# A change to a kernel

A Trainium2 kernel in raw Bass for eight cores. Each change is traced through the code before it is run; then its result is given, and at the end why.

## The inputs

From the reference program:

~~~python
kernel_name = 'mk_sandwich_d1_jaxref_1024_a1d1f6'
def setup_inputs(seed: int = 0):
    np.random.seed(seed)
    _w = jnp.asarray
    def _L0_attn_setup():
        import math
        import jax, jax.numpy as jnp
        import numpy as np
        B, T, E, H, L = (2, 2048, 1024, 16, 1024)
        key = jax.random.key(seed)
        ks = jax.random.split(key, 11)
        w = lambda k, shape: jax.random.normal(k, shape, jnp.float32) * 0.02
        return {'x': jax.random.normal(ks[0], (B, T, E), jnp.float32), 'Wq': w(ks[1], (E, E)), 'bq': jnp.zeros((E,), jnp.float32), 'Wk': w(ks[2], (E, E)), 'bk': jnp.zeros((E,), jnp.float32), 'Wv': w(ks[3], (E, E)), 'bv': jnp.zeros((E,), jnp.float32), 'Wl': w(ks[4], (E, L)), 'bl': jnp.zeros((L,), jnp.float32), 'Wo': w(ks[5], (L, E)), 'bo': jnp.zeros((E,), jnp.float32)}
    _L0_attn_in = _L0_attn_setup()
    def _L0_ffn_setup():
        import jax, jax.numpy as jnp
        import numpy as np
        B, S, D = (8, 4096, 1024)
        E, R, K = (6, 16, 2)
        key = jax.random.key(seed)
        ks = jax.random.split(key, 9)
        sc = 0.02
        return {'x': jax.random.normal(ks[0], (B, S, D), jnp.float32), 'base_W': jax.random.normal(ks[1], (D, D), jnp.float32) * sc, 'base_b': jax.random.normal(ks[2], (D,), jnp.float32) * sc, 'shared_A': jax.random.normal(ks[3], (R, D), jnp.float32) * sc, 'shared_B': jax.random.normal(ks[4], (D, R), jnp.float32) * sc, 'routed_A': jax.random.normal(ks[5], (E, R, D), jnp.float32) * sc, 'routed_B': jax.random.normal(ks[6], (E, D, R), jnp.float32) * sc, 'router_W': jax.random.normal(ks[7], (E, D), jnp.float32) * sc, 'router_b': jax.random.normal(ks[8], (E,), jnp.float32) * sc}
    _L0_ffn_in = _L0_ffn_setup()
    _d = {
        "L0_attn_x": _L0_attn_in["x"],
        "L0_attn_Wq": _L0_attn_in["Wq"],
        "L0_attn_bq": _L0_attn_in["bq"],
        "L0_attn_Wk": _L0_attn_in["Wk"],
        "L0_attn_bk": _L0_attn_in["bk"],
        "L0_attn_Wv": _L0_attn_in["Wv"],
        "L0_attn_bv": _L0_attn_in["bv"],
        "L0_attn_Wl": _L0_attn_in["Wl"],
        "L0_attn_bl": _L0_attn_in["bl"],
        "L0_attn_Wo": _L0_attn_in["Wo"],
        "L0_attn_bo": _L0_attn_in["bo"],
        "L0_ffn_base_W": _L0_ffn_in["base_W"],
        "L0_ffn_base_b": _L0_ffn_in["base_b"],
        "L0_ffn_shared_A": _L0_ffn_in["shared_A"],
        "L0_ffn_shared_B": _L0_ffn_in["shared_B"],
        "L0_ffn_routed_A": _L0_ffn_in["routed_A"],
        "L0_ffn_routed_B": _L0_ffn_in["routed_B"],
        "L0_ffn_router_W": _L0_ffn_in["router_W"],
        "L0_ffn_router_b": _L0_ffn_in["router_b"],
    }
    _x0 = _d["L0_attn_x"]
    _d["L0_attn_x"] = jax.random.normal(jax.random.fold_in(jax.random.key(seed), 1), (16, 2048, 1024), dtype=_x0.dtype)
    del _x0
    return _d
~~~

## The kernel

This version passes the check below. Parts that the changes do not touch are left out, as marked.

~~~python
import numpy as np
import ml_dtypes
from contextlib import ExitStack
import concourse.bass as bass
import concourse.mybir as mybir
from concourse.bass_utils import run_bass_kernel_spmd
F32 = mybir.dt.float32
BF16 = mybir.dt.bfloat16
U32 = mybir.dt.uint32
AF = mybir.ActivationFunctionType
ALU = mybir.AluOpType
NSEQ = 2
T = 2048
D = 1024
NCH = 8
SLT = 512
# ... lines 17 to 20 left out
class Prog:
    def __init__(self, nc, ctx):
        self.nc, self.ctx = nc, ctx
        self.q = {e: [] for e in "TVSGY"}
        self.sem = {e: self.new("s" + e) for e in "TVSGY"}
        self.seen = {e: {} for e in "TVSGY"}
    def new(self, name):
        return [self.ctx.enter_context(self.nc.semaphore(name)), 0]
    def wait(self, e, *toks):
        for tok in toks:
            if tok is None:
                continue
            if isinstance(tok, list):
                self.wait(e, *tok)
                continue
            sem, val = tok
            key = id(sem)
            if self.seen[e].get(key, 0) < val:
                self.seen[e][key] = val
                self.q[e].append(lambda eng, h=sem[0], v=val: eng.wait_ge(h, v))
    def op(self, e, fn, *toks):
        self.wait(e, *toks)
        sem = self.sem[e]
        sem[1] += 1
        self.q[e].append(lambda eng, fn=fn, h=sem[0]: fn(eng).then_inc(h, 1))
        return (sem, sem[1])
    def run(self, e, fn):
        self.q[e].append(fn)
    def dma(self, e, sem, out, in_, *toks):
        self.wait(e, *toks)
# ... lines 51 to 56 stand in the diff
    dw = {n: nc.dram_tensor(n, [D, D], F32, kind="ExternalInput").ap()
          for n in ("wq", "wkT", "wvT", "wl", "wo", "bwT")}
    dastk = nc.dram_tensor("astk", [D, NA], F32, kind="ExternalInput").ap()
    dbstk = nc.dram_tensor("bstk", [112, D], F32, kind="ExternalInput").ap()
    dbcols = nc.dram_tensor("bcols", [128, 32], F32, kind="ExternalInput").ap()
    drows = nc.dram_tensor("rows", [2, D], F32, kind="ExternalInput").ap()
    dsm = nc.dram_tensor("small", [128, 16], F32, kind="ExternalInput").ap()
    didb = nc.dram_tensor("identbf", [128, 128], BF16, kind="ExternalInput").ap()
    dout = nc.dram_tensor("out", [NSEQ, T, D], F32, kind="ExternalOutput").ap()
    q_scr = nc.dram_tensor("q_scr", [4, 128, NCH, SLT], BF16, kind="Internal").ap()
    k_scr = nc.dram_tensor("k_scr", [NCH, 128, T], BF16, kind="Internal").ap()
    u_scr = nc.dram_tensor("u_scr", [NSEQ, 16, 128, D], BF16, kind="Internal").ap()
    v_scr = nc.dram_tensor("v_scr", [NCH, 128, 16, 130], BF16, kind="Internal").ap()
    with ExitStack() as ctx:
        P = Prog(nc, ctx)
        base = (nc.sbuf_base + 31) // 32 * 32
        ctx.enter_context(nc.sbuf_tensor("slab", [128, 212480], mybir.dt.uint8))
        def at(name, off, shape, dt):
            return nc.alloc_sbuf_tensor_at(name, [128] + shape, dt, offset=base + off)
        wq_sb = at("wq_sb", 0, [NCH, D], BF16)
        wkl_sb = at("wkl_sb", 16384, [NCH, D], BF16)
        wvl_sb = at("wvl_sb", 32768, [NCH, D], BF16)
        k_sb = at("k_sb", 49152, [NCH, T], BF16)
        wkT_sb = at("wkT_sb", 65536, [NCH, D], BF16)
        v_sb = at("v_sb", 81920, [NCH, VJ], BF16)
        wvT_sb = at("wvT_sb", 98560, [NCH, D], BF16)
        X0 = 115200
        xfm = [at("xfm%d" % i, X0 + 8192 * i, [NCH, SLT], BF16) for i in range(4)]
        X1 = 147968
        wl_sb = at("wl_sb", X1, [NCH, D], BF16)
        q0_sb = [at("q0_sb%d" % i, 164352 + 4096 * i, [T], BF16) for i in range(2)]
        p_sb = [at("p_sb%d" % i, 172544 + 2048 * i, [1024], BF16) for i in range(4)]
        xst = [at("xst%d" % i, 180736 + 4096 * i, [D], F32) for i in range(3)]
        xn = [at("xn%d" % i, 193024 + 2048 * i, [D], BF16) for i in range(2)]
        xst += [at("xst%d" % (3 + i), 168448 + 4096 * i, [D], F32) for i in range(3)]
        xn += [at("xn%d" % (2 + i), 197120 + 2048 * i, [D], BF16) for i in range(2)]
        kq = [at("kq%d" % i, 197120 + 1024 * i, [SLT], BF16) for i in range(4)]
        vout = [at("vout%d" % i, 201216 + 1056 * i, [4, 130], BF16) for i in range(4)]
        u0 = [at("u0_%d" % i, 205440 + 512 * i, [2, 128], BF16) for i in range(4)]
        xfm += [at("xfm%d" % (4 + i), X1 + 8192 * i, [NCH, SLT], BF16) for i in range(2)]
        u_sb = [at("u_sb%d" % i, X0 + 4096 * i, [2, D], BF16) for i in range(2)]
# ... lines 98 to 110 stand in the diff
        tail = {"off": 207488}
        def sm(name, shape, dt):
            off = tail["off"]
            size = int(np.prod(shape)) * (2 if dt == BF16 else 4)
            tail["off"] = off + (size + 31) // 32 * 32
            assert tail["off"] <= 212480
            return at(name, off, shape, dt)
        bv_off = tail["off"]
        bvlb = sm("bvlb", [NCH, 128], BF16)
        identb = sm("identb", [128], BF16)
# ... lines 121 to 127 left out
        hs = [at("hs%d" % i, bv_off + 480 * i, [120], F32) for i in range(2)]
        hm = [at("hm%d" % i, bv_off + 960 + 256 * i, [128], BF16) for i in range(2)]
        hT = [at("hT%d" % i, bv_off + 1472 + 256 * i, [128], BF16) for i in range(2)]
# ... lines 131 to 140 left out
        bfree = {i: None for i in range(8)}
# ... lines 142 to 147 left out
            return b
        qc = P.new("qc")
        qw = {n: P.new("q_" + n) for n in ("wq0", "wq1", "wvTa", "wvTb", "wo", "bw", "fk", "fr", "fy")}
        qrow = [P.new("qrow%d" % i) for i in range(NCH)]
        qx = [P.new("qx%d" % i) for i in range(6)]
        qkq = [P.new("qkq%d" % i) for i in range(4)]
        qvo = [P.new("qvo%d" % i) for i in range(4)]
        qql = [P.new("qql%d" % i) for i in range(2)]
        qkl = [P.new("qkl%d" % i) for i in range(NCH)]
# ... lines 157 to 163 stand in the diff
            c_tok = P.dma("Y", qc, dst[:], src)
        rbias, iota, chalf = small[:, 0:6], small[:, 6:12], small[:, 12:13]
        def wsrc(name, lo=0, hi=D):
            return dw[name].rearrange("(k p) o -> p k o", p=128)[:, :, lo:hi]
        w_tok = {}
        def load_half(n, dst, src, h):
            w_tok["%s%d" % (n, h)] = P.dma("G", qw["%s%d" % (n, h)], dst[:, :, h * 512:(h + 1) * 512],
                                           wsrc(src, h * 512, (h + 1) * 512))
        w_row = []
        for k in range(NCH):
            P.dma("G", qrow[k], wkT_sb[:, k, :], dw["wkT"][k * 128:(k + 1) * 128, :])
            w_row.append(P.dma("G", qrow[k], wl_sb[:, k, :], dw["wl"][k * 128:(k + 1) * 128, :]))
        w_tok["bkv"] = P.dma("G", qw["fk"], bkvb[:], dbcols[:, 8:24])
        for i, n in enumerate(("wvTa", "wvTb")):
            w_tok[n] = P.dma("G", qw[n], wvT_sb[:, 4 * i:4 * i + 4, :],
# ... lines 179 to 181 left out
        state = {"evn": 0, "p0": True}
        def ev_eng():
            if not state["p0"]:
                return "V"
            state["evn"] += 1
            return "V" if state["evn"] % 2 else "S"
        def ev_bias(e, out, ps, col, scale, *toks):
            if e == "V":
                return P.op("V", lambda v: v.tensor_scalar(out, ps, col, scale, ALU.add, ALU.mult), *toks)
            if scale == 1.0:
                return P.op("S", lambda s: s.activation(out, ps, AF.Identity, bias=col, scale=1.0), *toks)
            return P.op("V", lambda v: v.tensor_scalar(out, ps, col, scale, ALU.add, ALU.mult), *toks)
        def ev_copy(e, out, ps, *toks):
            if e == "V":
                return P.op("V", lambda v: v.tensor_copy(out, ps), *toks)
            return P.op("S", lambda s: s.activation(out, ps, AF.Copy), *toks)
        def ln_stats(kind, slot, half, src, *toks):
            s6 = st[kind][slot][:, 6 * half:6 * half + 6]
            return P.op("V", lambda v: v.bn_stats(s6, src), *toks)
        def ln_aggr(kind, slot, *toks):
            o, i = st[kind][slot][:, 12:14], st[kind][slot][:, 0:12]
            return P.op("V", lambda v: v.bn_aggr(o, i), *toks)
        def ln_rstd(kind, slot, tok):
            s_, r_ = st[kind][slot], rs[kind][slot]
            a = P.op("G", lambda g: g.tensor_scalar(r_[:, 0:1], s_[:, 13:14], EPS, None, ALU.add), tok)
# ... lines 207 to 209 left out
        def ln_apply(e, kind, slot, out, src, *toks):
            r_ = rs[kind][slot]
            if e == "S":
                return P.op("S", lambda a: a.activation(out, src, AF.Identity, bias=r_[:, 2:3], scale=r_[:, 1:2]),
                            *toks)
            return P.op("G", lambda g: g.tensor_scalar(out, src, r_[:, 1:2], r_[:, 2:3], ALU.mult, ALU.add), *toks)
        xload = {"n": 0, "free": [None] * 6}
        def load_x(seq, t, *toks):
            slot = xload["n"] % (6 if state["p0"] else 3)
            xload["n"] += 1
            return slot, P.dma("Y", qx[slot], xst[slot][:], dx[seq, t * 128:(t + 1) * 128, :],
                               xload["free"][slot], *toks)
        xn_free = [None] * 4
        xn_slot = {}
        xfm_free = [None] * 6
        ln_n = {"a": 0}
        xn_tok = {}
        xq = {}
        def pre_x(seq, t):
            xq[seq, t] = load_x(seq, t, w_tok["wvTa"] if (seq, t) == (0, 0) else None)
        def ln_in(seq, t):
            slot, xt = xq[seq, t]
            n = ln_n["a"]
            ln_n["a"] += 1
            ring4, xs = n % 4, n % (4 if state["p0"] else 2)
            xn_slot[n] = xs
            a0 = ln_stats("a", ring4, 0, xst[slot][:, 0:512], xt, xn_tok.get(n - 4))
            a1 = ln_stats("a", ring4, 1, xst[slot][:, 512:1024])
            ag = ln_aggr("a", ring4, a1)
            rt = ln_rstd("a", ring4, ag)
            tok = ln_apply("S" if state["p0"] else "G", "a", ring4, xn[xs][:], xst[slot][:], rt, xn_free[xs])
            xload["free"][slot] = tok
            xn_tok[n] = tok
# ... lines 243 to 248 stand in the diff
            def mm(t):
                for c in range(NCH):
                    r = t.transpose(pb[:, c * 128:(c + 1) * 128], xn[xs][:, c * 128:(c + 1) * 128], identb[:])
                return r
            tt_ = P.op("T", mm, xn_tok[n], bfree[b], c_tok)
            xn_free[xs] = tt_
            e = ev_eng()
            ev = ev_copy(e, xfm[f][:, :, tt * 128:(tt + 1) * 128],
                         pb.rearrange("p (c t) -> p c t", c=NCH), tt_, xfm_free[f])
            bfree[b] = ev
            xfm_tok.setdefault(f, {})[tt] = ev
# ... lines 260 to 268 left out
        def q_group(seq, sl, f, mo):
            def evict(pa, tok):
                if seq == 0:
# ... lines 272 to 277 left out
                kq_free[s] = P.dma("Y", qkq[s], q_scr[sl, :, mo, :], kq[s][:], ev)
                q_store.setdefault(sl, []).append(kq_free[s])
                return ev
            def gate():
                return [xfm_tok[f][i] for i in range(4)] + [w_tok["wq%d" % (mo // 4)]]
            return late_group(SLT, lambda k: wq_sb[:, k, mo * 128:(mo + 1) * 128],
                              lambda k: xfm[f][:, k, :], NCH, evict, gate)
        def late_group(out_cols, lhs, rhs, nk, evict, gate, parts=None, gate2=None, big=True):
# ... lines 286 to 288 left out
            def part(i):
# ... lines 290 to 294 left out
                def mm(t):
# ... lines 296 to 298 left out
                if i == 0:
                    P.wait("T", gate(), bfree[b])
                if i == parts - 1 and gate2 is not None:
                    P.wait("T", gate2())
                if i < parts - 1:
                    P.run("T", mm)
                else:
                    bfree[b] = evict(bank(b), P.op("T", mm))
            return [(step * out_cols / 512.0, (lambda i=i: part(i)), None) for i in range(parts)]
        def k_group(seq, sl, f, mo):
            def evict(pa, tok):
                if seq == 0:
# ... lines 311 to 315 left out
                if mo in kv_last:
                    ev = ev_bias("V", k_sb[:, mo, sl * SLT:(sl + 1) * SLT], pa, bklc[:, mo:mo + 1], 1.0, tok,
                                 kv_last[mo], w_tok["bkl%d" % (mo // 4)])
                    k1_tok.setdefault(mo, []).append(ev)
# ... lines 320 to 323 left out
                kq_free[s] = P.dma("Y", qkq[s], k_scr[mo, :, sl * SLT:(sl + 1) * SLT], kq[s][:], ev)
                k_store.setdefault(mo, []).append((sl, kq_free[s]))
                return ev
            return late_group(SLT, lambda k: wkl_sb[:, k, mo * 128:(mo + 1) * 128],
                              lambda k: xfm[f][:, k, :], NCH, evict,
                              lambda: [xfm_tok[f][i] for i in range(4)] + [w_tok["wkl%d" % (mo // 4)]])
# ... lines 330 to 332 left out
        def v0_group(sl, j):
            box = {}
            def part(i):
# ... lines 336 to 339 left out
                tt, k0 = i // 2, (i % 2) * 4
                def mm(t):
                    for k in range(k0, k0 + 4):
                        r = t.matmul(pa[:, tt * 128:(tt + 1) * 128], xfm[sl][:, k, tt * 128:(tt + 1) * 128],
                                     wvl_sb[:, k, j * 128:(j + 1) * 128], start=(k == 0), stop=(k == NCH - 1))
                    return r
                if i == 0:
                    P.wait("T", [xfm_tok[sl][x] for x in range(4)], w_tok["wvl%d" % (j // 4)], bfree[b])
                if i < 7:
                    P.run("T", mm)
                    return
                tok = P.op("T", mm)
                dst = v_sb[:, j, sl * 520:(sl + 1) * 520].rearrange("p (a c) -> p a c", c=65)[:, :, 0:64]
                v_ev[sl, j] = ev_copy(ev_eng(), dst, pa.rearrange("p (a c) -> p a c", c=64), tok,
# ... lines 354 to 356 left out
        def v_group(sl, f, tt, jh):
            t = sl * 4 + tt
            def evict(pa, tok):
                src = pa.rearrange("p (j h c) -> p j h c", j=4, h=2)
# ... lines 361 to 385 left out
        def pe_done():
            return (P.sem["T"], P.sem["T"][1])
        ln_of = {}
# ... lines 389 to 408 left out
        def fold_first():
            toks = []
            for k in range(NCH):
                def mm(t, k=k, lo=0, hi=NCH):
# ... lines 413 to 416 left out
                P.wait("T", w_row[k])
                if k < NCH - 1:
                    P.run("T", mm)
                else:
                    for i in range(NCH):
                        toks.append(P.op("T", lambda t, i=i: mm(t, NCH - 1, i, i + 1)))
            for i in range(NCH):
                bfree[i] = ev_copy(ev_eng(), wkl_sb[:, i, 0:512], bank(i), toks[i])
                w_tok.setdefault("wkl0", []).append(bfree[i])
        def fold_bias(n, h):
# ... lines 427 to 429 left out
            def mm(t):
# ... lines 431 to 436 left out
            tok = P.op("T", mm, w_row, w_tok["bkv"], bfree[b])
            o = c0 + 4 * h
            ev = P.op("V", lambda v: v.tensor_tensor(bklc[:, o:o + 4], pa[:, 0:4],
                                                     bcols[:, 24 + 4 * h:28 + 4 * h], ALU.add), tok, c_tok)
            bfree[b] = ev
            w_tok["b%sl%d" % (n, h)] = ev
        def tile0(t):
            ln0(t + 2)
            tr_in(ln_of[0, t], t // 4, t % 4)
# ... lines 446 to 466 left out
        state["p0"] = False
        p0_free = [xload["free"][3:6]]
        for i in range(4):
            kq_free[i] = xn_free[2 + i // 2]
        filler = []
        due = {}
        clock = {"m": 0}
        NSTEP = NSEQ * 8 * 8 * 8
        NM = NSTEP // 2
        state["tail"] = False
        def later(dm, fn):
            if state["tail"]:
                fn()
            else:
                due.setdefault(clock["m"] + dm, []).append(fn)
        def add(fn, cost=0.0, ready=None):
            filler.append((cost, fn, ready))
        mark = {}
        def done_at(name):
            mark[name] = clock["m"]
        def past(name, dm):
            return lambda: state["tail"] or name in mark and clock["m"] >= mark[name] + dm
        def held(group, ready):
            return [(group[0][0], group[0][1], ready)] + group[1:]
        def in1_ln(t):
            ln_of[1, t] = ln_in(1, t)
            if t + 3 < 16:
                pre_x(1, t + 3)
        def fold_end():
            tok = pe_done()
            xfm_free[4] = xfm_free[5] = tok
# ... lines 498 to 502 left out
        def head_pair(j):
            out = []
            for sl in range(4):
                out += k_group(0, sl, sl, j) if j > 0 else []
                if j == 0:
                    out += q_group(0, sl, sl, 0) if sl > 0 else []
                    continue
                if j == 2:
                    out += within(q_group(0, sl, sl, j), first[sl])
                    if sl < 2:
                        out.append((0.0, lambda sl=sl: in1_ln(sl + 2), None))
                else:
                    out += q_group(0, sl, sl, j)
                out += v0_group(sl, j)
# ... lines 517 to 523 stand in the diff
            f = 4 + sl % 2
            qs = [q_group(1, sl, f, mo) for mo in range(NCH)]
            if sl == 3:
                qs.append([(0.0, lambda: load_late("wo"), None)])
            qs += [k_group(1, sl, f, mo) for mo in range(NCH)]
            if sl == 3:
                qs.append([(0.0, lambda: load_late("bw"), None)])
            qs += [v_group(sl, f, tt, jh) for tt in range(4) for jh in range(2)]
            if sl < 3:
# ... lines 533 to 539 stand in the diff
            ones.append([(0.0, lambda f=f: xfm_free.__setitem__(f, pe_done()), None)])
        need = {}
        fold_end()
        for t in range(3):
            add(lambda t=t: pre_x(1, t))
        filler += head_pair(0)
        hp = head_pair(1)
        filler += hp[:60]
        for i in range(2):
            add(lambda i=i: in1_ln(i))
# ... lines 550 to 553 left out
        for j in range(2, 8):
            filler += head_pair(j)
            need[j] = len(filler)
            if j == 7:
                add(lambda: x0_end())
# ... lines 559 to 564 left out
            load_q(0)
            load_q(1)
        def load_late(which):
            if which == "wo":
                w_tok["wo"] = P.dma("G", qw["wo"], wo_sb[:], wsrc("wo"), pe_done(), fdone["x0"])
                w_tok["astk"] = P.dma("G", qw["fr"], astk[:], dastk.rearrange("(k p) o -> p k o", p=128))
                w_tok["astk"] = P.dma("G", qw["fr"], bstk[0:112, :], dbstk)
            else:
                w_tok["bw"] = P.dma("G", qw["bw"], bw_sb[:], wsrc("bwT"), pe_done())
# ... lines 574 to 580 stand in the diff
        z_out, z_half = {}, []
        fb_tok = {}
        def ffn_begin():
            fb_tok["a1"] = [pe_done()] + [v for v in kq_free if v] + [v for v in vo_free if v]
            t1 = P.dma("S", qw["fy"], bo_t[:], bcast_row(drows, 0), fb_tok["a1"])
            t2 = P.dma("S", qw["fy"], bb_t[:], bcast_row(drows, 1), fb_tok["a1"])
            fb_tok["rows"] = t2
            for i in range(2):
                P.op("V", lambda v, i=i: v.memset(lg[i][:, 6:8], -1e30))
                w_tok["lgpad"] = P.op("V", lambda v, i=i: v.memset(gt[i][:, 22:24], -1.0))
        def bcast_row(d, i):
            return d[i:i + 1, :].to_broadcast([128, D])
        bo_evs = []
        def bo_quanta():
            out = []
            for h in range(2):
                def evict(pa, tok, h=h):
                    ev = P.op("V", lambda v: v.tensor_tensor(bo_t[:, h * 512:(h + 1) * 512], pa,
                                                             bo_t[:, h * 512:(h + 1) * 512], ALU.add),
                              tok, fb_tok["rows"])
                    bo_evs.append(ev)
                    return ev
                out += late_group(512, lambda k: bvlb[:, k, :], lambda k, h=h: wo_sb[:, k, h * 512:(h + 1) * 512],
                                  NCH, evict, lambda: [w_tok["bvlb"], w_tok["wo"]])
# ... lines 605 to 639 stand in the diff
        def norm_add(n, kind, out, x, ag, done, *toks):
            rt = ln_rstd(kind, n % 4, ag)
            if n < NT - 1:
                yt = ln_apply("G", kind, n % 4, out[:], out[:], rt)
                done(P.op("G", lambda g: g.tensor_tensor(out[:], out[:], x[:], ALU.add), yt, *toks), None)
                return
            def half(i):
                o, r = out[:, i * 512:(i + 1) * 512], x[:, i * 512:(i + 1) * 512]
                yt = ln_apply("S", kind, n % 4, o, o, rt)
                adds.append(lambda: done(P.op("V", lambda v: v.tensor_tensor(o, o, r, ALU.add), yt, *toks), i))
            half(0)
            half(1)
        def flush():
# ... lines 653 to 659 stand in the diff
                          tok, bo_evs, x2_free[xs] if h == 0 else None, fb_tok["a1"])
                a = ln_stats("z", n % 4, h, o, ev)
                if h == 1:
                    u_free[s] = tok
                    ag = ln_aggr("z", n % 4, a)
                    slot, xt = res[n]
                    def done(tok2, half):
                        z_out[n] = xload["free"][slot] = tok2
                        if half is not None:
                            z_half.append(tok2)
                    norm_add(n, "z", x2[xs], xst[slot], ag, done, xt)
                    done_at(("z", n))
                return ev
            return late_group(512, lambda k: ut[s][:, k, :], lambda k: wo_sb[:, k, h * 512:(h + 1) * 512],
                              NCH, evict, lambda: [ut_tok[n], w_tok["wo"]])
        xn3_free = [None, None]
        xn3_tok = {}
        def ln3(n):
            xs, s = n % 4, n % 2
            done_at(("x", n))
            ln_stats("x", n % 4, 0, x2[xs][:, 0:512], z_half[0] if n == NT - 1 else z_out[n])
            a = ln_stats("x", n % 4, 1, x2[xs][:, 512:1024], z_out[n])
            ag = ln_aggr("x", n % 4, a)
            rt = ln_rstd("x", n % 4, ag)
            xn3_tok[n] = ln_apply("S" if n == NT - 1 else "G", "x", n % 4, xn3[s][:], x2[xs][:], rt, xn3_free[s],
                                  fb_tok["a1"])
        x3_free = [None, None]
# ... lines 687 to 692 stand in the diff
                for c in range(NCH):
                    r = t.transpose(pb[:, c * 128:(c + 1) * 128], xn3[s][:, c * 128:(c + 1) * 128], identb[:])
                return r
            tok = P.op("T", mm, xn3_tok[n], bfree[b])
            xn3_free[s] = tok
            done_at(("t", n))
            x3_tok[n] = ev_copy("V", x3fm[s][:], pb.rearrange("p (c t) -> p c t", c=NCH), tok, x3_free[s],
                                fb_tok["a1"])
            bfree[b] = x3_tok[n]
        hm_tok, hm_done = {}, {}
        def h_group(n):
            s = n % 2
            def evict(pa, tok):
                ev = P.op("V", lambda v: v.tensor_copy(hs[s][:, 0:NA], pa[:, 0:NA]), tok)
                g_, i_ = gt[s], gi[s]
                t0 = P.op("V", lambda v: v.tensor_tensor(lg[s][:, 0:6], hs[s][:, 112:118], rbias, ALU.add),
                          ev, w_tok["lgpad"])
                t1 = P.op("V", lambda v: v.max(g_[:, 0:8], lg[s][:]), t0)
                t2 = P.op("V", lambda v: v.tensor_scalar(g_[:, 8:9], g_[:, 0:1], -1.0, None, ALU.mult), t1)
                def exps():
                    hm_tok[n] = P.op("S", lambda a: a.activation(
                        g_[:, 16:22], lg[s][:, 0:6], AF.Exp, bias=g_[:, 8:9], scale=1.0, accum_out=g_[:, 9:10]), t2)
                    done_at(("e", n))
                later(2, exps)
                return ev
            return late_group(NA, lambda k: x3fm[s][:, k, :], lambda k: astk[:, k, :], NCH, evict,
                              lambda: [x3_tok[n], w_tok["astk"]], parts=1, big=False)
        gate_mid = {}
        def gate_a(n):
# ... lines 722 to 724 left out
            a = P.op("V", lambda v: v.tensor_tensor(g_[:, 12:13], g_[:, 24:25], g_[:, 25:26], ALU.add), m)
            P.op("V", lambda v: v.max_index(i_[:], g_[:, 24:32], g_[:, 16:24]))
            b = P.op("V", lambda v: v.scalar_tensor_tensor(g_[:, 13:14], g_[:, 9:10], 1e-6, g_[:, 12:13],
                                                           ALU.mult, ALU.add), a)
            P.op("V", lambda v: v.reciprocal(g_[:, 46:47], g_[:, 13:14]), b)
            gate_mid[n] = P.op("V", lambda v: v.tensor_copy(g_[:, 14:16], i_[:, 0:2]))
            done_at(("ga", n))
        def gate_b(n):
            s = n % 2
            g_ = gt[s]
            P.op("V", lambda v: v.tensor_scalar(g_[:, 32:38], iota, g_[:, 14:15], g_[:, 24:25],
                                                ALU.is_equal, ALU.mult), gate_mid[n])
            d = P.op("V", lambda v: v.tensor_scalar(g_[:, 40:46], iota, g_[:, 15:16], g_[:, 25:26],
                                                    ALU.is_equal, ALU.mult))
            P.op("V", lambda v: v.tensor_copy(hm[s][:, 0:16], hs[s][:, 0:16]), hT_free[s])
            e = P.op("V", lambda v: v.tensor_tensor(g_[:, 32:38], g_[:, 32:38], g_[:, 40:46], ALU.add), d)
            w = P.op("V", lambda v: v.tensor_scalar(g_[:, 32:38], g_[:, 32:38], g_[:, 46:47], None, ALU.mult), e)
            hm_done[n] = P.op("V", lambda v: v.tensor_tensor(
                hm[s][:, 16:112].rearrange("p (e r) -> p e r", e=6),
                hs[s][:, 16:112].rearrange("p (e r) -> p e r", e=6),
                g_[:, 32:38].unsqueeze(2).to_broadcast([128, 6, 16]), ALU.mult), w)
            done_at(("gb", n))
# ... lines 747 to 749 left out
        def tr_h(n):
            s = n % 2
            b = next_bank()
            pb = bank(b).bitcast(BF16)
            tok = P.op("T", lambda t: t.transpose(pb[0:112, 0:128], hm[s][:, 0:112], identb[:]),
                       hm_done[n], bfree[b])
            hT_free[s] = tok
            done_at(("h", n))
            hT_tok[n] = ev_copy("V", hT[s][0:112, :], pb[0:112, 0:128], tok, y_done.get(n - 2))
            bfree[b] = hT_tok[n]
        y_done = {}
        last_out = []
        def y_group(n, h):
            s, xs, ys = n % 2, n % 4, n % 2
            seq, t = tile_of(n)
            def lhs(k):
                return x3fm[s][:, k, :] if k < NCH else hT[s][0:112, :]
            def rhs(k):
                return bw_sb[:, k, h * 512:(h + 1) * 512] if k < NCH else bstk[0:112, h * 512:(h + 1) * 512]
            def evict(pa, tok):
                o = y_sb[ys][:, h * 512:(h + 1) * 512]
                ev = P.op("V", lambda v: v.tensor_tensor(o, pa, bb_t[:, h * 512:(h + 1) * 512], ALU.add),
                          tok, y_free[ys] if h == 0 else None, fb_tok["rows"], q0_last[7])
                a = ln_stats("y", n % 4, h, o, ev)
                if h == 1:
                    x3_free[s] = tok
                    y_done[n] = tok
                    ag = ln_aggr("y", n % 4, a)
                    def done(tok2, half):
                        x2_free[xs] = tok2
                        lo, hi = (0, D) if half is None else (half * 512, (half + 1) * 512)
                        y_free[ys] = P.dma("Y", qy[ys], dout[seq, t * 128:(t + 1) * 128, lo:hi],
                                           y_sb[ys][:, lo:hi], tok2)
                    norm_add(n, "y", y_sb[ys], x2[xs], ag, done)
                return ev
            return late_group(512, lhs, rhs, NCH + 1, evict, lambda: [x3_tok[n], w_tok["bw"]],
                              gate2=lambda: [hT_tok[n], w_tok["astk"]])
        add(ffn_begin)
# ... lines 788 to 801 stand in the diff
            y = y_group(n, h)
            return y[:8] + held(y[8:], past(("h", n), 1))
        def gates(n, i):
            if i == 0:
                add(lambda: gate_a(n), 0.0, past(("e", n), 1))
# ... lines 807 to 814 stand in the diff
            filler += z0[6:]
            if n + 2 < NT - 3:
                if not late(n + 2):
                    add(lambda n=n: load_u(n + 2), 0.0, lambda n=n: u_ready(n + 2))
            elif late(n + 1):
                at_late.append(len(filler))
                add(lambda n=n: load_u(n + 1), 0.0, lambda n=n: u_ready(n + 1))
                add(lambda n=n: load_u(n + 2), 0.0, lambda n=n: u_ready(n + 2))
            z1 = z_group(n, 1)
            filler += z1[:4] + (t3_of(n - 1) if n > 0 else []) + z1[4:6]
            if n > 1:
                gates(n - 2, 1)
            filler += z1[6:]
# ... lines 828 to 834 stand in the diff
            filler += y1[4:6]
            add(lambda n=n: ln3(n), 0.0, past(("z", n), 3))
            filler += y1[6:]
        n_mid = len(filler)
# ... lines 839 to 845 stand in the diff
        filler += z1[:4] + th_of(a) + z1[4:]
        y0, y1 = y_of(a, 0), y_of(a, 1)
        filler += y0[:4] + h_of(b) + y0[4:] + y1[:2]
        add(lambda: ln3(c), 0.0, past(("z", c), 3))
        filler += y1[2:]
        gates(b, 0)
        filler += t3_of(c)
        gates(b, 1)
        y0, y1 = y_of(b, 0), y_of(b, 1)
        filler += y0[:2] + th_of(b) + y0[2:5] + h_of(c) + y0[5:] + y1
# ... lines 856 to 858 left out
        filler += th_of(c) + y_of(c, 0) + y_of(c, 1)
        n_keep = len(filler) - n_keep
        def last_tile():
# ... lines 862 to 865 left out
            tr_u(d)
            drain(0, 3.0)
            run(z_group(d, 0))
            run(z_group(d, 1))
# ... lines 870 to 873 left out
            tr3(d)
            run(h_group(d))
            y0, y1 = y_group(d, 0), y_group(d, 1)
            run(y0[:8])
            gate_a(d)
            gate_b(d)
            run(y1[:8])
            tr_h(d)
            run(y0[8:])
            run(y1[8:])
# ... lines 884 to 888 left out
        def load_q(sl):
            q_ld[sl] = P.dma("Y", qql[sl % 2], q_sb[sl % 2][:], q_scr[sl], q_store[sl], q_last.get(sl - 2),
                             fdone["x0"])
        def load_kv(j):
            for sl, tok in k_store.get(j, []):
                k1_tok.setdefault(j, []).append(
                    P.dma("Y", qkl[j], k_sb[:, j, sl * SLT:(sl + 1) * SLT], k_scr[j, :, sl * SLT:(sl + 1) * SLT],
                          tok, kv_last[j]))
            vs = v_store.get(j, [])
            for i in range(0, len(vs), 4):
                t0, n = vs[i][0], len(vs[i:i + 4])
                assert [t for t, _ in vs[i:i + 4]] == list(range(t0, t0 + n))
                v1_tok.setdefault(j, []).append(
                    P.dma("Y", qvl[j], v_sb[:, j, t0 * 130:(t0 + n) * 130],
# ... lines 903 to 913 left out
        def qk(g):
            u, s, _, seq, tq, j, half = where(g)
            slot = g % 2
            qa = (q0_sb[j % 2][:, tq * 256:(tq + 1) * 256] if seq == 0 else
# ... lines 918 to 921 left out
            def mm(t):
# ... lines 923 to 930 left out
            if seq == 0:
# ... lines 932 to 934 left out
            tok = P.op("T", mm, kw, exp_tok.get(g - 2),
                       bfree[2 * slot] if g < 2 else None, bfree[2 * slot + 1] if g < 2 else None)
            if seq == 0:
# ... lines 938 to 943 left out
        def pv(g):
            u, s, end, seq, tq, j, half = where(g)
            ps = p_sb[g % 4]
            n, w, nq = (2, 256, 2) if half is None else (4, 128, 1)
            def mm(t):
                for ci in range(n):
                    c = n * s + ci
                    for h in range(2):
                        for qh in range(nq):
                            o = (qh * 2 + h) * 65
                            p0 = h * 512 + ci * w + qh * 128
                            r = t.matmul(av[u % 2][:, o:o + 65], ps[:, p0:p0 + 128],
# ... lines 956 to 959 left out
            vw = v_ev[s // 2, j] if seq == 0 else v1_tok[j]
            av_tok[g] = P.op("T", mm, exp_tok[g], vw, mul_tok.get(u - 2) if s == 0 else None,
                             bfree[4 + u] if u < 2 and s == 0 else None)
            if end:
                unit_end(u, seq, tq, j, half, av_tok[g])
        def unit_end(u, seq, tq, j, half, tok):
# ... lines 966 to 972 left out
            if seq == 0:
                o = u0[u % 4][:]
                free = u0_free.get(u - 4)
            else:
                o = u_sb[n4 % 2][:, :, j * 128:(j + 1) * 128]
                if half is not None:
                    o = o[:, half:half + 1, :]
                free = [u_tok[n4 - 2][1] if n4 >= 10 and j == 0 else None, fdone["x0"]]
            o = o.rearrange("p q (h c) -> p q h c", h=2)
            mul_tok[u] = P.op("V", lambda v: v.tensor_tensor(o, i0, i1, ALU.mult), rc, free)
            if seq == 0:
                def store():
                    u0_free[u] = P.dma("Y", qu0[u % 4], u_scr[0, 2 * tq:2 * tq + 2, :, j * 128:(j + 1) * 128]
                                       .rearrange("t p c -> p t c"), u0[u % 4][:], mul_tok[u])
                    old = u_tok.get(tq, (None, [], 0))
                    u_tok[tq] = (mul_tok[u], old[1] + [u0_free[u]], clock["m"])
# ... lines 989 to 992 left out
            elif j == 7 and half is not None:
                u_last[NT - 2 + half] = (mul_tok[u], clock["m"])
            elif j == 7:
                u_tok[n4] = (mul_tok[u], [P.dma("Y", qus[n4 % 2],
                                                u_scr[1, 2 * tq:2 * tq + 2].rearrange("t p c -> p t c"),
                                                u_sb[n4 % 2][:], mul_tok[u])], clock["m"])
# ... lines 999 to 1037 left out
                pv(2 * m - 2)
                pv(2 * m - 1)
        pv(NSTEP - 2)
        pv(NSTEP - 1)
        for m in range(NM, NM + 3):
            clock["m"] = m
            tick()
        state["tail"] = True
        for i in range(4):
            bfree[i] = exp_tok[NSTEP - 1]
# ... lines 1048 to 1054 stand in the diff
        def _(t):
            for f in P.q["T"]:
                f(t)
        @block.vector
        def _(v):
            for f in P.q["V"]:
                f(v)
        @block.scalar
        def _(s):
# ... lines 1064 to 1070 left out
        def _(y):
            for f in P.q["Y"]:
                f(y)
    return nc
def _prep(inp):
# ... lines 1076 to 1087 left out
    astk = np.zeros((D, NA), np.float32)
    astk[:, 0:16] = shA.T
    bstk = np.zeros((112, D), np.float32)
    bstk[0:16] = shB.T
    for e in range(6):
        astk[:, 16 + 16 * e:32 + 16 * e] = rA[e].T
        bstk[16 + 16 * e:32 + 16 * e] = rB[e].T
    astk[:, 112:118] = rW.T
    bcols = np.zeros((128, 32), np.float32)
    for i, b in enumerate([bq, bk, bv, bl]):
        bcols[:, 8 * i:8 * (i + 1)] = b.reshape(8, 128).T
# ... lines 1099 to 1102 left out
    common = dict(
        wq=Wq, wkT=np.ascontiguousarray(Wk.T), wvT=np.ascontiguousarray(Wv.T), wl=Wl, wo=Wo,
        bwT=np.ascontiguousarray(bW.T), astk=astk, bstk=bstk, bcols=bcols, rows=np.stack([bo, bb]),
# ... lines 1106 to 1108 left out
def kernel(**inp):
# ... lines 1110 to 1113 left out
    res = run_bass_kernel_spmd(nc, in_maps, core_ids=list(range(8)))
    out = np.concatenate([r["out"] for r in res.results], axis=0)
    return out.reshape(16, T, D)
~~~

## The check

Each version is built for the chip and then run in the instruction-level simulator with its race detector on. The run must end, and the outputs must be finite and agree with the reference within bounds. A version can fail by a data race, a semaphore race, a deadlock, NaN or inf, wrong values, a read of memory that it has not written, or a refusal by the build. The simulator fills memory that was never written with NaN and refuses most reads of bytes that still belong to an earlier tile.

## Change 1, to the kernel above

~~~diff
--- before.py
+++ after.py
@@ -51,6 +51,13 @@
         sem[1] += 16
         self.q[e].append(lambda eng, o=out, i=in_, h=sem[0]: eng.dma_start(out=o, in_=i).then_inc(h, 16))
         return (sem, sem[1])
+    def dma_blocks(self, e, sem, out, in_, *toks):
+        self.wait(e, *toks)
+        for c in range(NCH):
+            sem[1] += 16
+            self.q[e].append(lambda eng, o=out[:, c, :], i=in_[:, c * 128:(c + 1) * 128], h=sem[0]:
+                             eng.dma_start(out=o, in_=i, transpose=True).then_inc(h, 16))
+        return (sem, sem[1])
 def build_nc():
     nc = bass.Bass("TRN2", target_bir_lowering=False, detect_race_conditions=False)
     dx = nc.dram_tensor("x", [NSEQ, T, D], F32, kind="ExternalInput").ap()
@@ -98,13 +105,13 @@
         q_sb = [at("q_sb%d" % i, X0 + 8192 + 8192 * i, [NCH, SLT], BF16) for i in range(2)]
         astk = at("astk_sb", X0 + 24576, [NCH, NA], BF16)
         bstk = at("bstk_sb", X0 + 26464, [D], BF16)
-        urow = [at("urow%d" % i, X0 + 28544 + 2048 * i, [D], BF16) for i in range(2)]
+        ut = [at("ut%d" % i, X0 + 28544 + 2048 * i, [NCH, 128], BF16) for i in range(2)]
         wo_sb = at("wo_sb", 0, [NCH, D], BF16)
         bw_sb = at("bw_sb", 16384, [NCH, D], BF16)
         x2 = [at("x2_%d" % i, 32768 + 4096 * i, [D], F32) for i in range(4)]
         bo_t = at("bo_t", X1, [D], F32)
         bb_t = at("bb_t", X1 + 4096, [D], F32)
-        ut = [at("ut%d" % i, X1 + 8192 + 2048 * i, [NCH, 128], BF16) for i in range(2)]
+        ut += [at("ut%d" % (2 + i), X1 + 8192 + 2048 * i, [NCH, 128], BF16) for i in range(2)]
         x3fm = [at("x3fm%d" % i, X1 + 12288 + 2048 * i, [NCH, 128], BF16) for i in range(2)]
         xn3 = xn
         y_sb = [at("y_sb%d" % i, 164352 + 4096 * i, [D], F32) for i in range(2)]
@@ -157,7 +164,9 @@
         qvl = [P.new("qvl%d" % i) for i in range(NCH)]
         qu0 = [P.new("qu0_%d" % i) for i in range(4)]
         qus = [P.new("qus%d" % i) for i in range(2)]
-        qur = [P.new("qur%d" % i) for i in range(2)]
+        qur = [P.new("qur%d" % i) for i in range(4)]
+        qxf = [P.new("qxf%d" % i) for i in range(2)]
+        qx3 = [P.new("qx3_%d" % i) for i in range(2)]
         qy = [P.new("qy%d" % i) for i in range(2)]
         c_tok = None
         for dst, src in ((identb, didb), (bcols, dbcols), (small, dsm)):
@@ -243,6 +252,13 @@
             return n
         xfm_tok = {}
         def tr_in(n, f, tt):
+            if not state["p0"]:
+                xs = xn_slot[n]
+                tok = P.dma_blocks("Y", qxf[f - 4], xfm[f][:, :, tt * 128:(tt + 1) * 128], xn[xs], xn_tok[n],
+                                   xfm_free[f])
+                xn_free[xs] = tok
+                xfm_tok.setdefault(f, {})[tt] = tok
+                return
             b = next_bank()
             pb = bank(b).bitcast(BF16)
             xs = xn_slot[n]
@@ -517,7 +533,7 @@
             return out
         fdone = {}
         ones = []
-        first = [(2.0, lambda tt=tt: tr_in(ln_of[1, tt], 4, tt), None) for tt in range(4)]
+        first = [(0.0, lambda tt=tt: tr_in(ln_of[1, tt], 4, tt), None) for tt in range(4)]
         def within(group, item, at=4):
             return group[:at] + [item] + group[at:]
         for sl in range(4):
@@ -533,7 +549,7 @@
                 for tt in range(3, -1, -1):
                     t = (sl + 1) * 4 + tt
                     i = len(qs) * (2 * tt + 2) // 9
-                    qs[i] = within(qs[i], (2.0, lambda t=t, tt=tt, f=f: tr_in(ln_of[1, t], 9 - f, tt), None))
+                    qs[i] = within(qs[i], (0.0, lambda t=t, tt=tt, f=f: tr_in(ln_of[1, t], 9 - f, tt), None))
                     i = len(qs) * (2 * tt + 1) // 9 - 1
                     qs.insert(i, [(0.0, lambda t=t: in1_ln(t), None)])
             ones += qs
@@ -574,7 +590,7 @@
         NT = NSEQ * 16
         u_tok = {}
         u_last = {}
-        u_free = [None, None]
+        u_free = [None] * 4
         ut_tok = {}
         x2_free = [None] * 4
         res = {}
@@ -605,35 +621,30 @@
             return out
         def tile_of(n):
             return n // 16, n % 16
-        u_ld = {}
-        urow_free = [None, None]
         def u_ready(n):
             if n >= NT - 2:
                 return n in u_last and clock["m"] >= u_last[n][1] + 1
             return (n // 2 in u_tok and len(u_tok[n // 2][1]) == (8 if n < 16 else 1)
                     and clock["m"] >= u_tok[n // 2][2] + 1)
         def load_u(n):
-            if n < NSEQ * 16 - 2:
-                seq, t = tile_of(n)
-                done_at(("l", n))
-                u_ld[n] = P.dma("Y", qur[n % 2], urow[n % 2][:], u_scr[seq, t], u_tok[n // 2][1],
-                                urow_free[n % 2], fb_tok["a1"])
+            seq, t = tile_of(n)
+            done_at(("l", n))
+            ut_tok[n] = P.dma_blocks("Y", qur[n % 4], ut[n % 4], u_scr[seq, t], u_tok[n // 2][1],
+                                     u_free[n % 4], fb_tok["a1"])
+        def load_r(n):
+            res[n] = load_x(*tile_of(n))
         def tr_u(n):
-            seq, t = tile_of(n)
-            s, us = n % 2, (n // 2) % 2
-            last = n >= NSEQ * 16 - 2
-            src = u_sb[us][:, t % 2, :] if last else urow[s][:]
-            res[n] = load_x(seq, t)
+            load_r(n)
             b = next_bank()
             pb = bank(b).bitcast(BF16)
             def mm(e):
                 for c in range(NCH):
-                    r = e.transpose(pb[:, c * 128:(c + 1) * 128], src[:, c * 128:(c + 1) * 128], identb[:])
+                    r = e.transpose(pb[:, c * 128:(c + 1) * 128],
+                                    u_sb[1][:, n % 2, c * 128:(c + 1) * 128], identb[:])
                 return r
-            tok = P.op("T", mm, u_last[n][0] if last else u_ld[n], bfree[b])
-            urow_free[s] = tok
-            done_at(("u", n))
-            ut_tok[n] = ev_copy("V", ut[s][:], pb.rearrange("p (c t) -> p c t", c=NCH), tok, u_free[s],
+            tok = P.op("T", mm, u_last[n][0], bfree[b])
+            done_at(("l", n))
+            ut_tok[n] = ev_copy("V", ut[n % 4][:], pb.rearrange("p (c t) -> p c t", c=NCH), tok, u_free[n % 4],
                                 fb_tok["a1"])
             bfree[b] = ut_tok[n]
         adds = []
@@ -653,7 +664,7 @@
             while adds:
                 adds.pop(0)()
         def z_group(n, h):
-            s, xs = n % 2, n % 4
+            s, xs = n % 4, n % 4
             def evict(pa, tok):
                 o = x2[xs][:, h * 512:(h + 1) * 512]
                 ev = P.op("V", lambda v: v.tensor_tensor(o, pa, bo_t[:, h * 512:(h + 1) * 512], ALU.add),
@@ -687,6 +698,11 @@
         x3_tok = {}
         def tr3(n):
             s = n % 2
+            if n < NT - 2:
+                done_at(("t", n))
+                x3_tok[n] = P.dma_blocks("Y", qx3[s], x3fm[s], xn3[s], xn3_tok[n], x3_free[s], fb_tok["a1"])
+                xn3_free[s] = x3_tok[n]
+                return
             b = next_bank()
             pb = bank(b).bitcast(BF16)
             def mm(t):
@@ -788,14 +804,14 @@
         add(lambda: load_u(0), 0.0, lambda: u_ready(0))
         add(lambda: load_u(1), 0.0, lambda: u_ready(1))
         filler += bo_quanta()
-        add(lambda: tr_u(0), 2.0, past(("l", 0), 2))
+        add(lambda: load_r(0))
         def late(n):
             return n == NT - 4
         at_late = []
         def t3_of(n):
-            return [(2.0, lambda: tr3(n), past(("x", n), 3))]
+            return [(0.0 if n < NT - 2 else 2.0, lambda: tr3(n), past(("x", n), 3))]
         def h_of(n):
-            return held(h_group(n), past(("t", n), 1))
+            return held(h_group(n), past(("t", n), 3 if n < NT - 2 else 1))
         def th_of(n):
             return [(0.25, lambda: tr_h(n), past(("gb", n), 1))]
         def y_of(n, h):
@@ -807,8 +823,8 @@
             else:
                 add(lambda: gate_b(n), 0.0, past(("ga", n), 1))
         for n in range(NT - 2):
-            tu = [(2.0, lambda n=n: tr_u(n + 1), past(("l", n + 1), 2))] if n + 1 < NT - 2 else []
-            z0 = held(z_group(n, 0), past(("u", n), 1))
+            tu = [(0.0, lambda n=n: load_r(n + 1), None)] if n + 1 < NT - 2 else []
+            z0 = held(z_group(n, 0), past(("l", n), 3))
             filler += z0[:4] + ([] if late(n + 1) else tu) + z0[4:6]
             if n > 1:
                 gates(n - 2, 0)
@@ -828,7 +844,7 @@
             h = h_of(n - 1) if n > 0 else []
             if n > 1:
                 y0, y1 = y_of(n - 2, 0), y_of(n - 2, 1)
-                filler += y0[:2] + th_of(n - 2) + y0[2:6] + h + y0[6:] + y1[:4] + (tu if late(n + 1) else [])
+                filler += y0[:2] + th_of(n - 2) + y0[2:] + y1[:2] + h + y1[2:4] + (tu if late(n + 1) else [])
             else:
                 filler += h
                 y1 = []
@@ -839,7 +855,7 @@
         a, b, c, d = range(NT - 4, NT)
         add(lambda: tr_u(c), 2.0, lambda: u_ready(c))
         gates(a, 0)
-        z0 = held(z_group(c, 0), past(("u", c), 1))
+        z0 = held(z_group(c, 0), past(("l", c), 1))
         filler += z0[:4] + t3_of(b) + z0[4:]
         gates(a, 1)
         z1 = z_group(c, 1)
@@ -1048,7 +1064,7 @@
         bfree[4], bfree[5] = mul_tok[NU + 14], mul_tok[NU + 15]
         ring["list"], ring["n"] = [0, 1, 2, 3, 4, 5, 6, 7], 0
         last_tile()
-        for sem in [qc, *qw.values(), *qrow, *qx, *qkq, *qvo, *qql, *qkl, *qvl, *qu0, *qus, *qur, *qy]:
+        for sem in [qc, *qw.values(), *qrow, *qx, *qkq, *qvo, *qql, *qkl, *qvl, *qu0, *qus, *qur, *qxf, *qx3, *qy]:
             P.wait("Y", (sem, sem[1]))
         block = ctx.enter_context(nc.Block())
         @block.tensor
~~~

### Trace

1. Hunks in order.
- `dma_blocks`: one wait, then 8 DMAs with `transpose=True`, `out[:, c, :]` from `in_[:, c*128:(c+1)*128]`, +16 each on one semaphore; the token is the total after 128.
- `urow` goes; `ut[0..1]` take its bytes at X0+28544, `ut[2..3]` sit at X1+8192.
- `qur` grows to 4; new `qxf[0..1]`, `qx3[0..1]`.
- `tr_in` outside p0: `xn[xs]` to `xfm[f]` on Y, semaphore `qxf[f - 4]`.
- Two cost changes, 2.0 to 0.0, for those `tr_in` items.
- `u_free` has 4 entries.
- `load_u`: transposing DMAs `u_scr[seq, t]` to `ut[n % 4]`; new `load_r`; `tr_u` reads `u_sb[1]`, marks `("l", n)`.
- `z_group`: `s = n % 4`.
- `tr3` for n < 30: `xn3[s]` to `x3fm[s]` on `qx3[s]`.
- Filler order, costs and `past` marks; the final wait list gains `qxf`, `qx3`.

2. Is the transposing DMA legal? The Trainium skill, "DMA: Bandwidth & Descriptors", requires HWDGE, an SBUF destination, a 2-byte dtype, partitions in multiples of 16 and 32-byte alignment. Y carries the plain loads and the closing waits; its block decorator is left out, and T, V, S, G account for the other four engines, so Y is the sync queue. All operands are BF16 with 128 partitions. Offsets over the 32-aligned `base`: `ut[0]` 143744 = 4492·32, `ut[2]` 156160, `x3fm[0]` 160256, `xfm[4]` 147968, `xn[0]` 193024 = 6032·32; steps are 256 or 1024 bytes. Every `dma_blocks` call names "Y", so there is one transposing stream and the two-stream corruption does not arise.

3. Layout. The old PE path gave `pb[i, c*128+t] = src[t, c*128+i]`, copied as `p c t`. The DMA gives `out[i, c, t] = in[t, c*128+i]`. Same values. `ut[1]` ends at 147840, below X1 = 147968; `ut[3]` ends at X1+12288, where `x3fm[0]` starts. No overlap.

4. `qur[n % 4]`. n=0 raises `qur[0]` to 128; n=4 waits `u_free[0]`, the PE token of `z_group(0, 1)`, whose gate waited `ut_tok[0]` = 128. So the increments to 256 follow a wait for 128. Is `u_free[0]` set when `load_u(4)` is emitted? It is added in trip n=2, after `z_group(0, 1)` of trip 0. `load_u(28)` and `load_u(29)` are added in trip 27 and need z(24), z(25), both earlier. The DRAM source is ordered by `u_tok[n // 2][1]`. `tr_u(30)` and `tr_u(31)` write `ut[2]`, `ut[3]` behind `u_free[n % 4]`; the old index (30//2)%2 = 1 and t%2 = n%2 equal the new `u_sb[1][:, n % 2]`. This path closes.

5. `qx3[s]`. `tr3(n)` waits `xn3_tok[n]`; `ln3(n)` applied behind `xn3_free[s]` = `x3_tok[n-2]`, the full count of the previous batch. The overwrite of `x3fm[s]` waits `x3_free[s]`, set at the evict of `y_group(n-2, 1)`, emitted in trip n; `tr3(n)` is emitted in trip n+1. Moving `h` behind `y1[:2]` keeps `h_group(n-1)` before y(n-1) on PE, so that token still covers its read. Ordered.

6. `qxf[f - 4]`: who increments? The four tiles tt=0..3 of one slab share one semaphore. Slab 0 (f=4), with `xs = n % 2` outside p0 and four consecutive `ln_in` calls, slots a, b, a, b:
- tt=0: waits `xn_tok`, `xfm_free[4]`; 0 to 128; `xn_free[a]` = (qxf0, 128).
- tt=1: waits its own `xn_tok`, `xfm_free[4]`; 128 to 256; `xn_free[b]` = (qxf0, 256).
- tt=2: its `ln_apply` on G waits `xn_free[a]` = 128; then 256 to 384.
- tt=3: G waits 256; then 384 to 512.

The order in `head_pair(2)` confirms this: `first[0]`, `in1_ln(2)`, `first[1]`, `in1_ln(3)`.

7. Can only tt=0's DMAs meet the wait for 128? Tile 1's `ln_apply` was emitted earlier (`in1_ln(0)`, `in1_ln(1)` inside head pair 1) and waits an `xn_free` token from the p0 PE transposes. So tt=1's batch depends on nothing that follows completion of tt=0's batch. `xfm_free[4]` is a PE token from `fold_end`, already met. Could another Y wait between the two batches close it? Among what is printed between them: the `q_group` evict for sequence 0 (its body partly left out, on V behind a PE token) and `pre_x(1, 5)`, which waits `xload["free"][slot]`. With ring 3, that slot is tile 2's, just set to tile 2's `ln_apply` token, which waited (qxf0, 128). In this order Y does stand behind the wait for 128 before it issues tt=1. Likewise `pre_x(1, 6)` after `in1_ln(3)` puts 256 before tt=2. For slab 0 these two waits are unambiguous.

8. The rest of slab 0. tt=2 (to 384) and tt=3 (to 512) have no `in1_ln` between them (`if sl < 2`). `xn_free[a]` = 384 is waited by `in1_ln(4)`. tt=3 needs tile 3's apply, which waited only 256, so batches 2 and 3 are not ordered against each other by any printed line. The value 384 can then be made from increments of either batch. The Trainium skill, "DMA: Bandwidth & Descriptors", states that completion is not FIFO per issuing engine and that two DMAs in flight on one semaphore can fill each other's count. G's wait `qxf0 >= 384` is emitted after tt=3 is queued, and tt=3's increments (400 to 512) are not ordered after that wait. No printed wait on Y between the two batches names `qxf[0]` at 384.

9. Slabs 1 to 3. With len(qs) = 24 for sl=0, the positions run `in1_ln(4)`, `tr_in(4)`, `in1_ln(5)`, `tr_in(5)`, and so on, on `qxf[1]`. `tr_in(4)` gives 128. `in1_ln(5)` uses slot b and waits (qxf0, 512), not `qxf[1]`. `tr_in(5)` raises `qxf[1]` to 256 behind tile 5's apply alone. `in1_ln(6)` then waits (qxf1, 128), with batch 5 unordered against it. The same pattern recurs in each later slab. The PE gate waits 128, 256, 384, 512 in turn; the last covers its reads, but the first three are intermediate values too.

10. Consequence in memory: the G write of `xn[a]` for the next tile rests on that ambiguous count, so it may overlap the DMA reads of `xn[a]`. This race comes behind the wait in time. In practice a whole q group separates the batches, so values are likely right; the fault is one of ordering.

11. Removed waits. The PE transposes took `bfree[b]` and `c_tok`; no bank is used now, and `identb` was waited in p0. `load_r` keeps `load_x`'s `xload["free"][slot]` wait at the old position. New Y waits depend on G and PE tokens emitted earlier, so no cycle forms from emission order.

12. Weighing. Legality, layout, `qur` and `qx3` close. The open fault is `qxf`: four batches on one semaphore, with waits for 384 on `qxf[0]` and 128 on `qxf[1]` that a later batch's increments can meet. It is structural, present on every schedule, and met early in sequence 1's input phase. The race on `xn` ranks second; a refusal of an SBUF-to-SBUF transposing DMA with a strided destination is possible but not shown by any printed rule. The forecast is a semaphore race.

Verdict before the run: it fails with a semaphore race (chance of passing: 22 in 100).

### Result

The version failed with a semaphore race.

~~~text
SemaphoreRace: PE (I-2273) waits for semaphore $165 qxf0 >= 384, which can be met by SP (I-25190) (incremented it to 272), SP (I-25191) (incremented it to 288), SP (I-25192) (incremented it to 304), SP (I-25193) (incremented it to 320), SP (I-25194) (incremented it to 336), SP (I-25195) (incremented it to 352), SP (I-25196) (incremented it to 368), SP (I-25197) (incremented it to 384) and also by SP (I-25191) (incremented it to 288), SP (I-25192) (incremented it to 304), SP (I-25193) (incremented it to 320), SP (I-25194) (incremented it to 336), SP (I-25195) (incremented it to 352), SP (I-25196) (incremented it to 368), SP (I-25197) (incremented it to 384), SP (I-25200) (incremented it to 400): on hardware the wait may pass after either.
~~~

## Trying a fix

Step 8 already found this fault. The message's PE wait `qxf0 >= 384` counts increments 272 to 384 of tile tt=2, while tile tt=3 can supply 400 instead of 272. One repair is to order each batch behind its predecessor on its semaphore; indexing by `xs` does so.

~~~diff
--- before.py
+++ after.py
@@ -255,5 +255,5 @@
             if not state["p0"]:
                 xs = xn_slot[n]
-                tok = P.dma_blocks("Y", qxf[f - 4], xfm[f][:, :, tt * 128:(tt + 1) * 128], xn[xs], xn_tok[n],
+                tok = P.dma_blocks("Y", qxf[xs], xfm[f][:, :, tt * 128:(tt + 1) * 128], xn[xs], xn_tok[n],
                                    xfm_free[f])
                 xn_free[xs] = tok
~~~

Outside p0 `xs` is 0 or 1. Batch n waits `xn_tok[n]`, whose apply on G waited the full count of batch n-2, now on the same semaphore, so its increments follow all that earlier waits counted; this covers the PE gate too. `qx3[s]` and `qur[n % 4]` already have such a chain. No semaphore or byte is added. The remaining risk is a fault hidden later, in the reordered output phase or a left-out line, so a pass is likely but not sure. Chance of passing: 80 in 100.

The patched version passed the check.

The pass confirms the reading of `qxf0`. Indexing by `xs` cures the fault with no added wait and gives up nothing of the change: batches of different slots may still overlap. `qur` and `qx3` need no mending. The patched version was not run on a chip.

## Why change 1 failed

The rule comes from the Trainium skill, "DMA: Bandwidth & Descriptors": completion is not FIFO per issuing engine, and DMAs in flight on one semaphore fill each other's count. Before the change, `xn_free[xs]` and `xfm_tok` held tokens of compute instructions, each a single increment on the semaphore of its in-order engine.

PE's wait for the third batch is followed by its wait for 512, which covers its reads. The wait (qxf1, 128) of `in1_ln(6)` in step 9 guards G's overwrite of `xn[xs]` alone, so a chip could be harmed there (not run).

The trace in hindsight. Step 8 decided it: `qxf0`, value 384, third against fourth batch. It named G's wait; the message reports PE's gate wait, which step 9 listed as an intermediate value. The report at 384, not 128 or 256, fits step 7. Step 2 inferred Y's engine from a left-out decorator; the message shows SP. Step 7 rested on a partly left-out evict; the positions in step 9 can be recounted from the printed `within` and `qs.insert` lines. The patched version settles that the build accepts the SBUF-to-SBUF transposing DMA. Step 10's race on `xn` and step 9's `qxf[1]` waits share the cause. The patched version has neither: a slot's next batch waits for an `ln_apply` that waited for the slot's previous count.

To carry over. When PE transposes are replaced by DMA batches whose tokens are waited separately, check for each waited value whether the next batch on that semaphore can be issued before the increments that the value counts have landed. If it can, give each batch in flight its own semaphore, or index the semaphore by the buffer slot whose reuse already waits for the previous batch.
